# Reordering the pipeline drain: the closing slots' PE context and output products, and the DVE layer-norm steps

A Trainium2 kernel in raw Bass, reviewed for correctness before it was run.

## The reference

~~~python
import numpy as np
import jax
import jax.numpy as jnp
def _softmax(x, axis=-1):
    return jax.nn.softmax(x, axis=axis)
def _gelu(x):
    return jax.nn.gelu(x, approximate=True)
def _silu(x):
    return jax.nn.silu(x)
def _sigmoid(x):
    return jax.nn.sigmoid(x)
def _layernorm(x, axis=-1, eps=1e-05):
    m = jnp.mean(x, axis=axis, keepdims=True)
    v = jnp.var(x, axis=axis, keepdims=True)
    return (x - m) / jnp.sqrt(v + eps)
def _scatter_add(tgt, idx, src, axis=0):
    return tgt.at[idx].add(src)
def _segment_sum(src, seg, n):
    return jax.ops.segment_sum(src, seg, n)
kernel_name = 'mk_adj_resnorm_d1_adj_r2_cd9158'
def setup_inputs(seed: int=0):
    np.random.seed(seed)
    _w = jnp.asarray
    def _rec_inputs():
        import jax
        import jax.numpy as jnp
        _gk = jax.random.key(seed)
        x = -0.0001538 + 1 * jax.random.normal(jax.random.fold_in(_gk, 1), (32, 256, 384), jnp.float32)
        _w = (1.0 + jnp.arange(256, dtype=jnp.float32)) ** (-0.5)
        _w = _w / _w.mean()
        _pij = jnp.clip(0.0625 * _w[:, None] * _w[None, :], 0.0, 1.0)
        _a = jax.random.uniform(jax.random.fold_in(_gk, 2), (32, 256, 256)) < _pij
        _a = jnp.logical_or(_a, jnp.eye(256, dtype=bool))
        adj = _a
        return (x, adj)
    x, adj = _rec_inputs()
    def _L0_gnn_setup():
        import jax, jax.numpy as jnp
        import numpy as np
        B, S, H = (4, 1024, 384)
        NUM_HEADS = 6
        HEAD_SIZE = H // NUM_HEADS
        NEG = -9000000000000000.0
        def _heads(x):
            b, s, _ = x.shape
            return x.reshape(b, s, NUM_HEADS, HEAD_SIZE).transpose(0, 2, 1, 3)
        key = jax.random.key(seed)
        ks = jax.random.split(key, 10)
        seq_inputs = jax.random.normal(ks[0], (B, S, H), dtype=jnp.float32)
        gm = jax.random.randint(ks[1], (B, S, S), 0, 2) > 0
        graph_mask = gm | jnp.eye(S, dtype=bool)[None]
        sc = 1.0 / np.sqrt(H)
        Wq = jax.random.normal(ks[2], (H, H), dtype=jnp.float32) * sc
        bq = jnp.zeros((H,), dtype=jnp.float32)
        Wk = jax.random.normal(ks[3], (H, H), dtype=jnp.float32) * sc
        bk = jnp.zeros((H,), dtype=jnp.float32)
        Wv = jax.random.normal(ks[4], (H, H), dtype=jnp.float32) * sc
        bv = jnp.zeros((H,), dtype=jnp.float32)
        Wf = jax.random.normal(ks[5], (H, H), dtype=jnp.float32) * sc
        bf = jnp.zeros((H,), dtype=jnp.float32)
        return {'seq_inputs': seq_inputs, 'Wq': Wq, 'bq': bq, 'Wk': Wk, 'bk': bk, 'Wv': Wv, 'bv': bv, 'Wf': Wf, 'bf': bf, 'graph_mask': graph_mask}
    _L0_gnn_all = _L0_gnn_setup()
    _L0_gnn_in = {k: v for k, v in _L0_gnn_all.items() if k in ('Wq', 'bq', 'Wk', 'bk', 'Wv', 'bv', 'Wf', 'bf')}
    del _L0_gnn_all
    return {'x': x, 'adj': adj, 'L0_gnn_Wq': _L0_gnn_in['Wq'], 'L0_gnn_bq': _L0_gnn_in['bq'], 'L0_gnn_Wk': _L0_gnn_in['Wk'], 'L0_gnn_bk': _L0_gnn_in['bk'], 'L0_gnn_Wv': _L0_gnn_in['Wv'], 'L0_gnn_bv': _L0_gnn_in['bv'], 'L0_gnn_Wf': _L0_gnn_in['Wf'], 'L0_gnn_bf': _L0_gnn_in['bf']}
def reference(x, adj, L0_gnn_Wq, L0_gnn_bq, L0_gnn_Wk, L0_gnn_bk, L0_gnn_Wv, L0_gnn_bv, L0_gnn_Wf, L0_gnn_bf):
    import jax
    import jax.numpy as jnp
    def _L0_gnn_ref(seq_inputs, Wq, bq, Wk, bk, Wv, bv, Wf, bf, graph_mask):
        import jax, jax.numpy as jnp
        import numpy as np
        B, S, H = (4, 1024, 384)
        NUM_HEADS = 6
        HEAD_SIZE = H // NUM_HEADS
        NEG = -9000000000000000.0
        def _heads(x):
            b, s, _ = x.shape
            return x.reshape(b, s, NUM_HEADS, HEAD_SIZE).transpose(0, 2, 1, 3)
        q = _heads(seq_inputs @ Wq + bq)
        k = _heads(seq_inputs @ Wk + bk)
        v = _heads(seq_inputs @ Wv + bv)
        scores = jnp.einsum('bhqd,bhkd->bhqk', q, k) / np.sqrt(HEAD_SIZE)
        bias = jnp.where(graph_mask, 0.0, NEG)[:, None]
        probs = jax.nn.softmax(scores + bias, axis=-1)
        ctx = jnp.einsum('bhqk,bhkd->bhqd', probs, v)
        ctx = ctx.transpose(0, 2, 1, 3).reshape(seq_inputs.shape[0], seq_inputs.shape[1], H)
        return ctx @ Wf + bf
    x = _layernorm(x + _L0_gnn_ref(x, L0_gnn_Wq, L0_gnn_bq, L0_gnn_Wk, L0_gnn_bk, L0_gnn_Wv, L0_gnn_bv, L0_gnn_Wf, L0_gnn_bf, adj), axis=-1)
    return x
_drawn_inputs = setup_inputs
def setup_inputs(seed=0):
    import zlib
    import numpy as np
    out = dict(_drawn_inputs(seed))
    spreads = {'L0_gnn_bq': (0.0, 0.276),
     'L0_gnn_bk': (0.0, 0.8),
     'L0_gnn_bv': (0.0, 0.1),
     'L0_gnn_bf': (0.0, 0.1)}
    factors = {}
    for name, (base, spread) in spreads.items():
        noise = np.random.default_rng([zlib.crc32(name.encode()), seed]).standard_normal(out[name].shape)
        drawn = base * np.exp(spread * noise) if base else spread * noise
        out[name] = jnp.asarray(drawn.astype(out[name].dtype))
    for name, factor in factors.items():
        out[name] = (out[name] * factor).astype(out[name].dtype)
    return out
~~~

## The kernel before

This version passed the check below.

~~~python
from contextlib import ExitStack
import numpy as np
import concourse.bass as bass
from concourse import mybir
from concourse.alu_op_type import AluOpType as ALU
F32 = mybir.dt.float32
F32R = mybir.dt.float32r
BF16 = mybir.dt.bfloat16
U8 = mybir.dt.uint8
ACT = mybir.ActivationFunctionType
P = 128
B, T, H = 32, 256, 384
HEADS = 6
D = H // HEADS
C = H // P
J = T // P
SCALE = 1.0 / float(np.sqrt(D))
NEG = -9000000000000000.0
LEAST_START = 3.0e38
EPS = 1e-5
WARMING = 14
LAST = B + 1
LOOP = (4, 30)
FIRST, OTHERS, ALL = slice(0, P), slice(P, H), slice(0, H)
PARTS = [("q", FIRST), ("k", FIRST), ("q", OTHERS), ("k", OTHERS), ("v", ALL), ("f", ALL)]
def build(nc, xT, x, adj, wq, wk, wv, wf, bias_cols, bf, eye, out):
    with ExitStack() as ctx:
        def sb(name, shape, dt=F32):
            return ctx.enter_context(nc.sbuf_tensor(name, shape, dt))
        def pair(name, shape, dt=F32):
            return [sb(f"{name}{i}", shape, dt) for i in range(2)]
        def bank(name):
            return ctx.enter_context(nc.psum_tensor(name, [P, 512], F32))
        def sem(name):
            return ctx.enter_context(nc.semaphore(name))
        def sems(name, n):
            return [sem(f"{name}{i}") for i in range(n)]
        w_raw = {k: sb(f"w{k}_raw", [P, C, H]) for k in "qkvf"}
        w_hi = {k: sb(f"w{k}_hi", [P, C, H], F32R) for k in "qkvf"}
        w_lo = {k: sb(f"w{k}_lo", [P, C, H], F32R) for k in "qkvf"}
        ident = sb("ident", [P, P])
        bcol = sb("bcol", [P, 3, C])
        bv_rep = sb("bv_rep", [P, C, P])
        bf_rows = sb("bf_rows", [P, H])
        shift = sb("shift", [P, H])
        xT_raw = pair("xT_raw", [P, C, T])
        xT_hi = pair("xT_hi", [P, C, T], F32R)
        xT_lo = pair("xT_lo", [P, C, T], F32R)
        resid = pair("resid", [P, J, H])
        adj_in = pair("adj_in", [P, J, T], U8)
        mask = pair("mask", [P, J, T], BF16)
        q_stack = pair("q_stack", [P, HEADS, T], F32R)
        k_high2 = pair("k_high2", [P, HEADS, T], F32R)
        k_low0 = pair("k_low0", [P, HEADS, T], F32R)
        v = pair("v", [P, J, H])
        probs = pair("probs", [P, HEADS, J, T])
        least = pair("least", [P, HEADS, J])
        total = pair("total", [P, HEADS, J])
        inv = pair("inv", [P, HEADS, J])
        probsT = sb("probsT", [P, HEADS, J, T])
        ctx_hi = pair("ctx_hi", [P, C, T], F32R)
        ctx_lo = pair("ctx_lo", [P, C, T], F32R)
        y = pair("y", [P, J, H])
        stats = sb("stats", [P, J, 6])
        mean_var = sb("mean_var", [P, J, 2])
        var_eps = sb("var_eps", [P, J])
        minus_half = sb("minus_half", [P, 1])
        rstd = sb("rstd", [P, J])
        bank_a, bank_b = bank("bank_a"), bank("bank_b")
        bank_s = [bank(f"bank_s{i}") for i in range(2)]
        bank_t = [bank(f"bank_t{i}") for i in range(2)]
        bank_c = [bank(f"bank_c{i}") for i in range(2)]
        O_BANK, V_BANK = [bank_b, bank_a], [bank_a, bank_b]
        def q_bank(n, c):
            if isinstance(n, int) and n < 2:
                return [bank_a, bank_t[0], bank_c[0]][c]
            return bank_a if isinstance(n, int) and n == 2 else [bank_a, bank_b, bank_a][c]
        def k_bank(n, c):
            if isinstance(n, int) and n < 2:
                return [bank_b, bank_t[1], bank_t[0]][c]
            return bank_b if isinstance(n, int) and n == 2 else [bank_a, bank_b, bank_b][c]
        w_in = sems("w_in", len(PARTS))
        w_hi_done, qk_lo_done, vf_lo_done = sem("w_hi_done"), sem("qk_lo_done"), sem("vf_lo_done")
        bcol_in = sem("bcol_in")
        small_in = sem("small_in")
        zeros_done, half_done = sem("zeros_done"), sem("half_done")
        bv_rep_done, shift_mm, shift_done = sem("bv_rep_done"), sem("shift_mm"), sem("shift_done")
        xT_in, x_in, adj_done_in = sems("xT_in", 2), sems("x_in", 2), sems("adj_in_done", 2)
        stored = sems("stored", 2)
        q_mm, k_mm, v_mm = sems("q_mm", C), sems("k_mm", C), sems("v_mm", J)
        s_mm, t_mm = sems("s_mm", HEADS), sems("t_mm", HEADS)
        c_mm, o_mm = sems("c_mm", C), sems("o_mm", J)
        q_hi_done, k_hi_done = sems("q_hi_done", C), sems("k_hi_done", C)
        exp_done, probsT_done = sems("exp_done", HEADS), sems("probsT_done", HEADS)
        ctx_hi_done, v_done = sems("ctx_hi_done", C), sems("v_done", J)
        x_hi_done, mask_done = sem("x_hi_done"), sem("mask_done")
        masked = sems("masked", HEADS)
        inv_done = sems("inv_done", HEADS)
        q_lo_done, k_lo_done, k_twice = sems("q_lo_done", C), sems("k_lo_done", C), sems("k_twice", C)
        ctx_lo_done = sems("ctx_lo_done", C)
        y_done, stats_done, mean_done = sems("y_done", J), sems("stats_done", J), sems("mean_done", J)
        var_done, normed = sems("var_done", J), sems("normed", J)
        x_lo_done, resid_done = sem("x_lo_done"), sem("resid_done")
        probs_done = sems("probs_done", HEADS)
        rstd_done = sems("rstd_done", J)
        def wait(engine, semaphore, batches, apart=False):
            if apart and not isinstance(batches, int):
                engine.wait_ge(small_in, 32)
            if not isinstance(batches, int) or batches > 0:
                engine.wait_ge(semaphore, batches)
        def dmas(n, par):
            return n * 8 + (16 - 8 * par)
        def slots(engine, slot, closing_slot):
            for s in range(LOOP[0]):
                slot(s, s % 2, s + 1)
            with engine.Fori(LOOP[0] + 1, LOOP[1], 2) as odd:
                slot(odd - 1, 0, odd)
                slot(odd, 1, odd + 1)
            for s in range(LOOP[1], B - 1):
                slot(s, s % 2, s + 1)
            for s in range(B - 1, LAST + 1):
                closing_slot(s, s % 2)
        def within(s, ahead):
            return not isinstance(s, int) or 0 <= s + ahead < B
        dram = {"q": wq, "k": wk, "v": wv, "f": wf}
        block = ctx.enter_context(nc.Block())
        @block.sync
        def _(sp):
            def load_xT(n, par):
                wait(sp, x_lo_done, n - 1, apart=True)
                sp.dma_start(xT_raw[par][:], xT[bass.ds(n, 1)].rearrange("b p c t -> p (b c) t")
                             ).then_inc(xT_in[par], 16)
            def load_adj(n, par):
                wait(sp, mask_done, n - 1, apart=True)
                sp.dma_start(adj_in[par][:], adj[bass.ds(n, 1)].rearrange("b p j t -> p (b j) t")
                             ).then_inc(adj_done_in[par], 16)
            def load_w(i):
                k, cols = PARTS[i]
                sp.dma_start(w_raw[k][:, :, cols], dram[k].rearrange("(c p) n -> p c n", p=P)[:, :, cols]
                             ).then_inc(w_in[i], 16)
            def slot(s, par, after):
                if within(s, 2):
                    load_xT(s + 2, par)
                    load_adj(s + 2, par)
                if within(s, 0):
                    wait(sp, y_done[J - 1], s - 1, apart=True)
                    sp.dma_start(resid[par][:], x[bass.ds(s, 1)].rearrange("b (j p) d -> p (b j) d", p=P)
                                 ).then_inc(x_in[par], 16)
                if within(s, -2):
                    wait(sp, normed[J - 1], s - 1, apart=True)
                    sp.dma_start(out[bass.ds(s - 2, 1)].rearrange("b (j p) d -> p (b j) d", p=P), y[par][:]
                                 ).then_inc(stored[par], 16)
            load_w(0)
            load_xT(0, 0)
            load_w(1)
            sp.dma_start(bcol[:], bias_cols).then_inc(bcol_in, 16)
            load_w(2)
            load_w(3)
            sp.dma_start(ident[:], eye).then_inc(small_in, 16)
            sp.dma_start(bf_rows[:], bf.to_broadcast((P, H))).then_inc(small_in, 16)
            load_w(4)
            load_xT(1, 1)
            load_adj(0, 0)
            load_w(5)
            load_adj(1, 1)
            slots(sp, slot, lambda s, par: slot(s, par, s + 1))
            for par in range(2):
                sp.wait_ge(stored[par], 16 * (B // 2))
        @block.tensor
        def _(pe):
            def product3(o, *three, gates=None):
                ops = ([(i, c) for c in range(C) for i in range(3)] if gates is None else
                       [(i, c) for i in range(3) for c in range(C)])
                for n, (i, c) in enumerate(ops):
                    if gates is not None and c == 0:
                        pe.wait_ge(*gates[i])
                    last = pe.matmul(o, *three[i](c), start=(n == 0), stop=(n == len(ops) - 1))
                return last
            def project(k, bank, c, par, gates=None):
                cols = slice(c * P, (c + 1) * P)
                return product3(bank[:, 0:T],
                                lambda i: (w_hi[k][:, i, cols], xT_hi[par][:, i, :]),
                                lambda i: (w_lo[k][:, i, cols], xT_hi[par][:, i, :]),
                                lambda i: (w_hi[k][:, i, cols], xT_lo[par][:, i, :]), gates=gates)
            def project_v(j, par, gates=None):
                rows = slice(j * P, (j + 1) * P)
                return product3(V_BANK[j][:, 0:H],
                                lambda i: (xT_hi[par][:, i, rows], w_hi["v"][:, i, :]),
                                lambda i: (xT_lo[par][:, i, rows], w_hi["v"][:, i, :]),
                                lambda i: (xT_hi[par][:, i, rows], w_lo["v"][:, i, :]), gates=gates)
            def scores(s, h, par):
                if h % 2 == 0:
                    wait(pe, q_lo_done[h // 2], s + 1)
                    wait(pe, k_twice[h // 2], s + 1)
                    wait(pe, k_lo_done[h // 2], s + 1)
                wait(pe, masked[(h - 2) % HEADS], s + 1 if h >= 2 else s)
                for j in range(J):
                    o = bank_s[h % 2][:, j * T:(j + 1) * T]
                    q = q_stack[par][:, h, j * P:(j + 1) * P]
                    pe.matmul(o, q, k_high2[par][:, h, :], start=True, stop=False)
                    last = pe.matmul(o, q, k_low0[par][:, h, :], start=False, stop=True)
                last.then_inc(s_mm[h], 1)
            def transposes(n, h, par):
                wait(pe, probs_done[h], n + 1)
                wait(pe, probsT_done[(h - 2) % HEADS], n + 1 if h >= 2 else n)
                for kc in range(J):
                    for j in range(J):
                        last = pe.transpose(bank_t[h % 2][:, kc * T + j * P:kc * T + (j + 1) * P],
                                            probs[par][:, h, j, kc * P:(kc + 1) * P], ident[:])
                last.then_inc(t_mm[h], 1)
            def context(n, c, par):
                if c == 0:
                    wait(pe, v_done[J - 1], n + 1)
                wait(pe, probsT_done[2 * c], n + 1)
                wait(pe, probsT_done[2 * c + 1], n + 1)
                wait(pe, ctx_lo_done[(2, 1, 0)[c]], n + 1 if c == 2 else n)
                for kc in range(J):
                    for e in range(2):
                        h = 2 * c + e
                        last = pe.matmul(bank_c[c % 2][e * D:(e + 1) * D, 0:T],
                                         v[par][:, kc, h * D:(h + 1) * D], probsT[:, h, kc, :],
                                         start=(kc == 0), stop=(kc == J - 1))
                last.then_inc(c_mm[c], 1)
            def out_product(n, j, par):
                rows = slice(j * P, (j + 1) * P)
                if j == 0:
                    wait(pe, ctx_lo_done[C - 1], n + 1)
                product3(O_BANK[j][:, 0:H],
                         lambda i: (ctx_hi[par][:, i, rows], w_hi["f"][:, i, :]),
                         lambda i: (ctx_hi[par][:, i, rows], w_lo["f"][:, i, :]),
                         lambda i: (ctx_lo[par][:, i, rows], w_hi["f"][:, i, :])).then_inc(o_mm[j], 1)
            def shift_product():
                pe.wait_ge(bv_rep_done, 1)
                pe.wait_ge(w_in[5], 16)
                for i in range(C):
                    last = pe.matmul(bank_c[1][:, 0:H], bv_rep[:, i, :], w_raw["f"][:, i, :],
                                     start=(i == 0), stop=(i == C - 1))
                last.then_inc(shift_mm, 1)
            def opening():
                pe.wait_ge(zeros_done, 1)
                for i in range(WARMING):
                    pe.matmul(bank_s[0][:, 0:T], k_low0[0][:, 0, 0:P], k_low0[0][:, 0, :], start=True, stop=True)
                pe.wait_ge(w_hi_done, 1)
                project("q", q_bank(0, 0), 0, 0, gates=[(x_hi_done, 1), (qk_lo_done, 1), (x_lo_done, 1)]
                        ).then_inc(q_mm[0], 1)
                pe.wait_ge(qk_lo_done, 2)
                project("k", k_bank(0, 0), 0, 0).then_inc(k_mm[0], 1)
                for c in range(1, C):
                    if c == 1:
                        pe.wait_ge(qk_lo_done, 3)
                    project("q", q_bank(0, c), c, 0).then_inc(q_mm[c], 1)
                    if c == 1:
                        pe.wait_ge(qk_lo_done, 4)
                    if c == 2:
                        pe.wait_ge(q_lo_done[1], 1)
                    project("k", k_bank(0, c), c, 0).then_inc(k_mm[c], 1)
                pe.wait_ge(q_lo_done[0], 1)
                project_v(0, 0, gates=[(w_hi_done, 5), (x_lo_done, 1), (vf_lo_done, 1)]).then_inc(v_mm[0], 1)
                pe.wait_ge(k_lo_done[0], 1)
                project_v(1, 0).then_inc(v_mm[1], 1)
            def slot(s, par, after):
                score, attend, outs = (within(s, a) for a in (0, -1, -2))
                old = 1 - par
                for c in range(C):
                    scores(s, 2 * c, par)
                    if c == 0:
                        wait(pe, x_lo_done, s + 2)
                    if c == 0:
                        wait(pe, v_done[0], s + 1)
                    elif outs:
                        wait(pe, y_done[c - 1], s - 1)
                    elif attend:
                        wait(pe, q_lo_done[c - 1], s + 2)
                    elif c == 1:
                        wait(pe, k_lo_done[2], s + 1)
                    else:
                        wait(pe, q_lo_done[2], s + 1)
                    project("q", q_bank(s + 1, c), c, old).then_inc(q_mm[c], 1)
                    if attend:
                        if c == 0 and not outs:
                            wait(pe, k_lo_done[2], s + 1)
                        transposes(s - 1, 2 * c, old)
                    if outs and c < J:
                        wait(pe, (v_done[1], k_lo_done[0])[c], (s + 1, s + 2)[c])
                        if isinstance(s, int) and s == 2 and c == 0:
                            pe.wait_ge(vf_lo_done, 2)
                        out_product(s - 2, c, par)
                    scores(s, 2 * c + 1, par)
                    if attend:
                        transposes(s - 1, 2 * c + 1, old)
                    if outs and c < J:
                        wait(pe, q_lo_done[c], s + 2)
                    elif c == 0:
                        wait(pe, v_done[1], s + 1)
                    elif attend:
                        wait(pe, k_lo_done[c - 1], s + 2)
                    elif c == 1:
                        wait(pe, k_lo_done[1], s + 1)
                    else:
                        wait(pe, q_lo_done[1], s + 2)
                    project("k", k_bank(s + 1, c), c, old).then_inc(k_mm[c], 1)
                    if attend:
                        context(s - 1, c, old)
                if not attend:
                    shift_product()
                wait(pe, q_lo_done[2 if attend else 0], s + 2)
                project_v(0, old).then_inc(v_mm[0], 1)
                wait(pe, k_lo_done[2 if attend else 0], s + 2)
                project_v(1, old).then_inc(v_mm[1], 1)
            def closing_slot(s, par):
                score, attend, outs = (within(s, a) for a in (0, -1, -2))
                old = 1 - par
                for c in range(C):
                    for h in (2 * c, 2 * c + 1):
                        if score:
                            scores(s, h, par)
                        if attend:
                            transposes(s - 1, h, old)
                    if c == 0:
                        if s == B - 1:
                            wait(pe, v_done[1], B)
                        else:
                            wait(pe, y_done[0], s - 2)
                        out_product(s - 2, 0, par)
                    elif attend:
                        context(s - 1, c - 1, old)
                if attend:
                    context(s - 1, C - 1, old)
                if s == B - 1:
                    wait(pe, v_done[0], B)
                else:
                    wait(pe, y_done[1], s - 2)
                out_product(s - 2, 1, par)
            opening()
            pe.wait_ge(small_in, 32)
            slots(pe, slot, closing_slot)
        @block.scalar
        def _(act):
            def high(i):
                k, cols = PARTS[i]
                act.wait_ge(w_in[i], 16)
                act.copy(w_hi[k][:, :, cols], w_raw[k][:, :, cols]).then_inc(w_hi_done, 1)
            def exps(s, h, par):
                wait(act, masked[h], s + 1)
                for j in range(J):
                    e = act.activation(probs[par][:, h, j, :], probs[par][:, h, j, :], ACT.Exp,
                                       bias=least[par][:, h, j:j + 1], scale=-1.0,
                                       accum_out=total[par][:, h, j:j + 1])
                e.then_inc(exp_done[h], 1)
            def q_high(n, c, par):
                wait(act, q_mm[c], n + 1)
                for e in range(2):
                    rows = slice(e * D, (e + 1) * D)
                    a = act.activation(q_stack[par][rows, 2 * c + e, :], q_bank(n, c)[rows, 0:T],
                                       ACT.Identity, bias=bcol[rows, 0, c:c + 1])
                a.then_inc(q_hi_done[c], 1)
            def k_high(n, c, par):
                wait(act, k_mm[c], n + 1)
                for e in range(2):
                    rows = slice(e * D, (e + 1) * D)
                    a = act.activation(k_high2[par][rows, 2 * c + e, :], k_bank(n, c)[rows, 0:T],
                                       ACT.Identity, bias=bcol[rows, 1, c:c + 1])
                a.then_inc(k_hi_done[c], 1)
            def copy_probsT(n, h):
                wait(act, t_mm[h], n + 1)
                wait(act, c_mm[h // 2], n)
                act.copy(probsT[:, h], bank_t[h % 2][:].rearrange("p (k t) -> p k t", k=J)
                         ).then_inc(probsT_done[h], 1)
            def ctx_high(n, c, par):
                wait(act, c_mm[c], n + 1)
                wait(act, o_mm[J - 1], n - 1)
                act.copy(ctx_hi[par][:, c, :], bank_c[c % 2][:, 0:T]).then_inc(ctx_hi_done[c], 1)
            def copy_v(n, j, par):
                wait(act, v_mm[j], n + 1)
                wait(act, c_mm[C - 1], n - 1)
                act.copy(v[par][:, j, :], V_BANK[j][:, 0:H]).then_inc(v_done[j], 1)
            def opening():
                for i in range(4):
                    high(i)
                act.wait_ge(bcol_in, 16)
                q_high(0, 0, 0)
                k_high(0, 0, 0)
                q_high(0, 1, 0)
                high(4)
                k_high(0, 1, 0)
                q_high(0, 2, 0)
                k_high(0, 2, 0)
                high(5)
                for j in range(J):
                    copy_v(0, j, 0)
            def slot(s, par, after):
                attend, outs = within(s, -1), within(s, -2)
                old = 1 - par
                for c in range(J):
                    q_high(s + 1, c, old)
                    if outs or not attend:
                        exps(s, 2 * c, par)
                    if attend:
                        copy_probsT(s - 1, 2 * c)
                        copy_probsT(s - 1, 2 * c + 1)
                    if attend and not outs:
                        exps(s, 2 * c, par)
                    k_high(s + 1, c, old)
                    exps(s, 2 * c + 1, par)
                    if attend:
                        ctx_high(s - 1, c, old)
                q_high(s + 1, 2, old)
                if attend:
                    copy_probsT(s - 1, 4)
                    copy_probsT(s - 1, 5)
                k_high(s + 1, 2, old)
                if attend:
                    ctx_high(s - 1, 2, old)
                for j in range(J):
                    exps(s, 4 + j, par)
                    copy_v(s + 1, j, old)
            def closing_slot(s, par):
                score, attend = within(s, 0), within(s, -1)
                for c in range(C):
                    for h in (2 * c, 2 * c + 1):
                        if score:
                            exps(s, h, par)
                        if attend:
                            copy_probsT(s - 1, h)
                    if attend and c > 0:
                        ctx_high(s - 1, c - 1, 1 - par)
                if attend:
                    ctx_high(s - 1, C - 1, 1 - par)
            opening()
            slots(act, slot, closing_slot)
        @block.vector
        def _(dve):
            def low(i):
                k, cols = PARTS[i]
                dve.wait_ge(w_hi_done, i + 1)
                dve.tensor_tensor(w_lo[k][:, :, cols], w_raw[k][:, :, cols], w_hi[k][:, :, cols].bitcast(F32),
                                  ALU.subtract).then_inc(qk_lo_done, 1)
            def x_high(n, par):
                dve.wait_ge(xT_in[par], dmas(n, par))
                dve.tensor_copy(xT_hi[par][:], xT_raw[par][:]).then_inc(x_hi_done, 1)
            def make_mask(n, par):
                dve.wait_ge(adj_done_in[par], dmas(n, par))
                dve.tensor_scalar(mask[par][:], adj_in[par][:], 1.0, -NEG / SCALE, ALU.subtract, ALU.mult
                                  ).then_inc(mask_done, 1)
            def mask_scores(after, h, par):
                wait(dve, s_mm[h], after, apart=True)
                if h == 0:
                    wait(dve, mask_done, after)
                for j in range(J):
                    m = dve.tensor_tensor_reduce(probs[par][:, h, j, :], bank_s[h % 2][:, j * T:(j + 1) * T],
                                                 mask[par][:, j, :], -SCALE, LEAST_START, ALU.add, ALU.min,
                                                 least[par][:, h, j:j + 1])
                m.then_inc(masked[h], 1)
            def invert(s, h, par):
                wait(dve, exp_done[h], s + 1)
                dve.reciprocal(inv[par][:, h, :], total[par][:, h, :]).then_inc(inv_done[h], 1)
            def q_low(n, c, par):
                wait(dve, q_hi_done[c], n + 1)
                for e in range(2):
                    rows, other = slice(e * D, (e + 1) * D), slice((1 - e) * D, (2 - e) * D)
                    o = dve.scalar_tensor_tensor(q_stack[par][other, 2 * c + e, :], q_bank(n, c)[rows, 0:T],
                                                 bcol[rows, 0, c:c + 1],
                                                 q_stack[par][rows, 2 * c + e, :].bitcast(F32),
                                                 ALU.add, ALU.subtract)
                o.then_inc(q_lo_done[c], 1)
            def k_low(n, c, par):
                wait(dve, k_hi_done[c], n + 1)
                for e in range(2):
                    rows = slice(e * D, (e + 1) * D)
                    o = dve.scalar_tensor_tensor(k_low0[par][rows, 2 * c + e, :], k_bank(n, c)[rows, 0:T],
                                                 bcol[rows, 1, c:c + 1],
                                                 k_high2[par][rows, 2 * c + e, :].bitcast(F32),
                                                 ALU.add, ALU.subtract)
                o.then_inc(k_lo_done[c], 1)
            def k_copy(c, par):
                for e in range(2):
                    rows, other = slice(e * D, (e + 1) * D), slice((1 - e) * D, (2 - e) * D)
                    o = dve.tensor_copy(k_high2[par][other, 2 * c + e, :], k_high2[par][rows, 2 * c + e, :])
                o.then_inc(k_twice[c], 1)
            def ctx_low(n, c, par):
                wait(dve, ctx_hi_done[c], n + 1)
                dve.tensor_tensor(ctx_lo[par][:, c, :], bank_c[c % 2][:, 0:T], ctx_hi[par][:, c, :].bitcast(F32),
                                  ALU.subtract).then_inc(ctx_lo_done[c], 1)
            def add_resid(n, j, par):
                wait(dve, o_mm[j], n + 1)
                if j == 0:
                    wait(dve, resid_done, n + 1)
                    if not isinstance(n, int) or n >= 2:
                        dve.wait_ge(stored[par], dmas(n - 2, par))
                dve.tensor_tensor(y[par][:, j, :], O_BANK[j][:, 0:H], resid[par][:, j, :], ALU.add
                                  ).then_inc(y_done[j], 1)
            def row_stats(n, j, par):
                wait(dve, y_done[j], n + 1)
                dve.bn_stats(stats[:, j, :], y[par][:, j, :]).then_inc(stats_done[j], 1)
            def mean_and_var(n, j):
                wait(dve, stats_done[j], n + 1, apart=True)
                dve.bn_aggr(mean_var[:, j, :], stats[:, j, :]).then_inc(mean_done[j], 1)
            def add_eps(n, j):
                wait(dve, mean_done[j], n + 1)
                dve.tensor_scalar(var_eps[:, j:j + 1], mean_var[:, j, 1:2], EPS, None, ALU.add
                                  ).then_inc(var_done[j], 1)
            def normalise(n, j, par):
                wait(dve, rstd_done[j], n + 1)
                dve.tensor_scalar(y[par][:, j, :], y[par][:, j, :], mean_var[:, j, 0:1], rstd[:, j:j + 1],
                                  ALU.subtract, ALU.mult).then_inc(normed[j], 1)
            def finish_pair(s, c, old):
                k_copy(c, old)
                if within(s, -1):
                    ctx_low(s - 1, c, old)
            def layer_norm(n, j, par):
                row_stats(n, j, par)
                mean_and_var(n, j)
                add_eps(n, j)
            def opening():
                x_high(0, 0)
                low(0)
                dve.wait_ge(x_hi_done, 1)
                dve.tensor_tensor(xT_lo[0][:], xT_raw[0][:], xT_hi[0][:].bitcast(F32), ALU.subtract
                                  ).then_inc(x_lo_done, 1)
                for i in range(1, 4):
                    low(i)
                dve.wait_ge(zeros_done, 2)
                q_low(0, 0, 0)
                k_low(0, 0, 0)
                k_copy(0, 0)
                q_low(0, 1, 0)
                k_low(0, 1, 0)
                k_copy(1, 0)
                x_high(1, 1)
                q_low(0, 2, 0)
                k_low(0, 2, 0)
                make_mask(0, 0)
                k_copy(2, 0)
                dve.tensor_copy(bv_rep[:], bcol[:, 2, :].unsqueeze(2).to_broadcast((P, C, P))
                                ).then_inc(bv_rep_done, 1)
            def slot(s, par, after):
                attend, outs = within(s, -1), within(s, -2)
                old = 1 - par
                if attend:
                    invert(s - 1, HEADS - 1, old)
                for c in range(C):
                    out_now = outs and c < J
                    mask_scores(after, 2 * c, par)
                    if c == 0 and within(s, 2):
                        x_high(s + 2, par)
                    if c > 0:
                        finish_pair(s, c - 1, old)
                        invert(s, 2 * c - 1, par)
                    q_low(s + 1, c, old)
                    if c < 2:
                        invert(s, 2 * c, par)
                    if outs and c == 1:
                        normalise(s - 2, 0, par)
                    if out_now:
                        add_resid(s - 2, c, par)
                    mask_scores(after, 2 * c + 1, par)
                    if out_now:
                        layer_norm(s - 2, c, par)
                    k_low(s + 1, c, old)
                    if outs and c == 2:
                        normalise(s - 2, 1, par)
                    if c == 2:
                        make_mask(s + 1, old)
                        invert(s, 2 * c, par)
                finish_pair(s, C - 1, old)
                if not attend:
                    dve.wait_ge(shift_mm, 1)
                    dve.tensor_tensor(shift[:], bank_c[1][:, 0:H], bf_rows[:], ALU.add).then_inc(shift_done, 1)
            def closing_slot(s, par):
                old = 1 - par
                if s == B - 1:
                    invert(s - 1, HEADS - 1, old)
                    for h in range(HEADS):
                        mask_scores(s + 1, h, par)
                        if h > 0:
                            invert(s, h - 1, par)
                        if h == 3:
                            add_resid(s - 2, 0, par)
                            layer_norm(s - 2, 0, par)
                        if h == 4:
                            ctx_low(s - 1, 0, old)
                    normalise(s - 2, 0, par)
                    ctx_low(s - 1, 1, old)
                    invert(s, HEADS - 1, par)
                    ctx_low(s - 1, 2, old)
                    add_resid(s - 2, 1, par)
                    layer_norm(s - 2, 1, par)
                elif s == B:
                    add_resid(s - 2, 0, par)
                    layer_norm(s - 2, 0, par)
                    normalise(s - 3, 1, old)
                    ctx_low(s - 1, 0, old)
                    normalise(s - 2, 0, par)
                    ctx_low(s - 1, 1, old)
                    ctx_low(s - 1, 2, old)
                    add_resid(s - 2, 1, par)
                    layer_norm(s - 2, 1, par)
                else:
                    add_resid(s - 2, 0, par)
                    layer_norm(s - 2, 0, par)
                    normalise(s - 3, 1, old)
                    add_resid(s - 2, 1, par)
                    layer_norm(s - 2, 1, par)
                    for j in range(J):
                        normalise(s - 2, j, par)
            opening()
            slots(dve, slot, closing_slot)
        @block.gpsimd
        def _(pool):
            def x_low(n, par):
                wait(pool, x_hi_done, n + 1)
                pool.tensor_tensor(xT_lo[par][:], xT_raw[par][:], xT_hi[par][:].bitcast(F32), ALU.subtract
                                   ).then_inc(x_lo_done, 1)
            def low(i):
                k, cols = PARTS[i]
                pool.wait_ge(w_hi_done, i + 1)
                pool.tensor_tensor(w_lo[k][:, :, cols], w_raw[k][:, :, cols], w_hi[k][:, :, cols].bitcast(F32),
                                   ALU.subtract).then_inc(vf_lo_done, 1)
            def add_shift(n, par):
                pool.wait_ge(x_in[par], dmas(n, par))
                pool.tensor_tensor(resid[par][:], resid[par][:],
                                   shift[:].unsqueeze(1).to_broadcast((P, J, H)), ALU.add
                                   ).then_inc(resid_done, 1)
            def divide(s, h, par):
                wait(pool, inv_done[h], s + 1)
                pool.tensor_tensor(probs[par][:, h], probs[par][:, h],
                                   inv[par][:, h, :].unsqueeze(2).to_broadcast((P, J, T)), ALU.mult
                                   ).then_inc(probs_done[h], 1)
            def inv_std(n, j):
                wait(pool, var_done[j], n + 1)
                pool.tensor_tensor(rstd[:, j:j + 1], var_eps[:, j:j + 1], minus_half[:], ALU.pow
                                   ).then_inc(rstd_done[j], 1)
            def slot(s, par, after):
                if within(s, -1):
                    divide(s - 1, HEADS - 1, 1 - par)
                for h in range(HEADS - 1):
                    if within(s, -2) and h in (1, 3):
                        inv_std(s - 2, h // 2)
                    divide(s, h, par)
                    if h == 0 and within(s, -1):
                        if isinstance(s, int) and s == 1:
                            pool.wait_ge(shift_done, 1)
                        add_shift(s - 1, 1 - par)
                    if h == 2 and within(s, 2):
                        x_low(s + 2, par)
            def closing_slot(s, par):
                if within(s, -1):
                    divide(s - 1, HEADS - 1, 1 - par)
                    add_shift(s - 1, 1 - par)
                for h in range(HEADS - 1):
                    if within(s, 0):
                        divide(s, h, par)
                    if h == 1:
                        inv_std(s - 2, 0)
                inv_std(s - 2, 1)
            pool.memset(minus_half[:], -0.5).then_inc(half_done, 1)
            for par in range(2):
                pool.memset(k_low0[par][:].bitcast(F32), 0.0).then_inc(zeros_done, 1)
            pool.wait_ge(half_done, 1)
            low(4)
            x_low(1, 1)
            low(5)
            slots(pool, slot, closing_slot)
_SHAPE = (B, T, H)
def kernel(x, adj, L0_gnn_Wq, L0_gnn_bq, L0_gnn_Wk, L0_gnn_bk, L0_gnn_Wv, L0_gnn_bv, L0_gnn_Wf, L0_gnn_bf):
    import concourse.bacc as bacc
    from concourse.bass_utils import run_bass_kernel_spmd
    x = np.asarray(x)
    cols = [np.asarray(b).reshape(C, P).T for b in (L0_gnn_bq, L0_gnn_bk, L0_gnn_bv)]
    arrays = {
        "xT": x.reshape(B, T, C, P).transpose(0, 3, 2, 1),
        "x": x,
        "adj": np.asarray(adj).reshape(B, J, P, T).transpose(0, 2, 1, 3),
        "wq": np.asarray(L0_gnn_Wq), "wk": np.asarray(L0_gnn_Wk),
        "wv": np.asarray(L0_gnn_Wv), "wf": np.asarray(L0_gnn_Wf),
        "bias_cols": np.stack(cols, axis=1),
        "bf": np.asarray(L0_gnn_bf).reshape(1, H),
        "eye": np.eye(P, dtype=np.float32),
    }
    arrays = {k: np.ascontiguousarray(a) for k, a in arrays.items()}
    nc = bacc.Bacc("TRN2", target_bir_lowering=False, num_devices=1)
    args = [nc.dram_tensor(f"{k}_dram", a.shape, mybir.dt.from_np(a.dtype), kind="ExternalInput").ap()
            for k, a in arrays.items()]
    out = nc.dram_tensor("out_dram", _SHAPE, F32, kind="ExternalOutput").ap()
    build(nc, *args, out)
    r = run_bass_kernel_spmd(nc, [{f"{k}_dram": a for k, a in arrays.items()}], core_ids=[0])
    return r.results[0]["out_dram"]
~~~

## The change

The change shortens the tail after the last batch has entered the pipeline. In slot 31 the tensor engine issues the second half of batch 29's output product before the last context product of batch 30, so the residual add and row statistics can start sooner. On the vector engine `layer_norm` is split, and an independent `ctx_low` or `normalise` is placed between `row_stats` and `mean_and_var` to fill the wait for the statistics. Arithmetic and semaphores stay the same; only the order changes.

~~~diff
--- before.py
+++ after.py
@@ -323,15 +323,17 @@
                             wait(pe, y_done[0], s - 2)
                         out_product(s - 2, 0, par)
                     elif attend:
                         context(s - 1, c - 1, old)
-                if attend:
+                if s == B:
                     context(s - 1, C - 1, old)
                 if s == B - 1:
                     wait(pe, v_done[0], B)
                 else:
                     wait(pe, y_done[1], s - 2)
                 out_product(s - 2, 1, par)
+                if s == B - 1:
+                    context(s - 1, C - 1, old)
             opening()
             pe.wait_ge(small_in, 32)
             slots(pe, slot, closing_slot)
         @block.scalar
@@ -581,11 +583,13 @@
                             ctx_low(s - 1, 0, old)
                     normalise(s - 2, 0, par)
                     ctx_low(s - 1, 1, old)
                     invert(s, HEADS - 1, par)
+                    add_resid(s - 2, 1, par)
+                    row_stats(s - 2, 1, par)
                     ctx_low(s - 1, 2, old)
-                    add_resid(s - 2, 1, par)
-                    layer_norm(s - 2, 1, par)
+                    mean_and_var(s - 2, 1)
+                    add_eps(s - 2, 1)
                 elif s == B:
                     add_resid(s - 2, 0, par)
                     layer_norm(s - 2, 0, par)
                     normalise(s - 3, 1, old)
@@ -597,11 +601,13 @@
                     layer_norm(s - 2, 1, par)
                 else:
                     add_resid(s - 2, 0, par)
                     layer_norm(s - 2, 0, par)
+                    add_resid(s - 2, 1, par)
+                    row_stats(s - 2, 1, par)
                     normalise(s - 3, 1, old)
-                    add_resid(s - 2, 1, par)
-                    layer_norm(s - 2, 1, par)
+                    mean_and_var(s - 2, 1)
+                    add_eps(s - 2, 1)
                     for j in range(J):
                         normalise(s - 2, j, par)
             opening()
             slots(dve, slot, closing_slot)
~~~

## The check

The check is the build for the chip, then a run in the instruction-level simulator with its race detector on. The run must end, and the outputs must be finite and agree with the reference within bounds. The ways it can end:

A. it passes
B. a data race: two accesses to the same memory (SBUF, PSUM or DRAM) that nothing orders, a PSUM bank conflict among them
C. a semaphore race: a wait that different increments can meet, or an increment or clear that is not ordered with a wait and can change what the wait sees
D. deadlock or hang: instructions wait on each other for ever, whether the build finds the cycle, the simulator stops, or the run times out
E. NaN or inf turns up in an output or on the way
F. wrong values: finite, but they differ from the reference by more than the check allows
G. a read of memory that was never written or still holds another tile's data, or an access out of bounds
H. the build refuses the kernel: no space, an operand or instruction that the hardware rules do not allow, or a check of the builder such as low-precision accumulation
I. the chip stops the program with an error

## The review, before the run

With `B = 32`, `closing_slot` runs for s = 31, 32 and 33. `attend` holds for 31 and 32 only, so `if s == B` plus the trailing `if s == B - 1` still issue `context(s - 1, C - 1, old)` once per attending slot. Every semaphore receives the same number of increments as before.

**PE, s = 31.** `out_product(29, 1)` now precedes `context(30, 2)`.
- The product writes `bank_a`. `wait(pe, v_done[0], B)` puts it after the copy of `project_v(0)`, the last user of that bank in slot 30.
- Its inputs are complete, because `out_product(29, 0)` already waited for `ctx_lo_done[2]` >= 30.
- `context(30, 2)` writes `bank_c[0]` and still waits for `ctx_lo_done[0]` >= 31, so both readers of `context(30, 0)` are finished.
- The next writer of `bank_a` is `out_product(30, 1)`. It waits for `y_done[1]` >= 30, which `add_resid(29, 1)` supplies.

**Deadlock, s = 31.** DVE now waits for `o_mm[1]` >= 30 before `ctx_low(30, 2)`. PE reaches that product after `context(30, 1)`, which needs only `probsT_done` and `ctx_lo_done[1]` >= 30. `context(30, 2)` needs `ctx_low(30, 0)`, which ran at h == 4. ACT's `ctx_high(30, 2)` follows from `c_mm[2]`. No cycle. In s = 32, `out_product(30, 0)` needs `ctx_lo_done[2]` >= 31, which DVE reaches at the end of slot 31.

**Deadlock, s = 33.** `add_resid(31, 1)` and `row_stats(31, 1)` now stand before `normalise(30, 1)`.
- SP holds the store of batch 30 until `normed[1]` >= 31. `add_resid(31, 0)` needs `stored[1]` >= 29*8+8 = 240, which is the store of batch 29, so there is no loop.
- The load of x[31] comes before the store of batch 29 in SP's order.
- `out_product(31, 1)` needs `y_done[1]` >= 31, from slot 32.

**Single-buffered statistics.**
- `stats[:, 1]`: `row_stats(31, 1)` overwrites what `mean_and_var(30, 1)` read. `add_eps(30, 1)` already made DVE wait for `mean_done[1]` >= 31. Safe. The same argument covers batch 29 in s = 31.
- `var_eps[:, 1]`: `add_eps(31, 1)` follows `normalise(30, 1)`, whose `rstd_done[1]` >= 31 wait proves that Pool has read the old value. Safe.
- `rstd[:, 1]`: Pool's `inv_std(31, 1)` waits for `var_done[1]` >= 32, raised by an instruction after `normalise(30, 1)` on DVE. The kernel already relies on a later increment covering earlier instructions, as in `k_copy`, where only the second copy increments. Safe.
- `mean_var[:, 1]`: `normalise(30, 1)` reads `mean_var[:, j, 0:1]`, and the next DVE instruction, `mean_and_var(31, 1)`, overwrites it. This is the doubtful place.

Previously `add_resid(31, 1)` and `row_stats(31, 1)` came after that `normalise`, so the `stats_done[1]` >= 32 wait proved it finished. Now that increment comes from before the `normalise`, and only DVE program order protects the pair.

It is a write after a read on one in-order engine. The Trainium skill's VectorE page gives same-engine read-after-write as the measured hazard, and says the next op normally starts only once the pipe empties. The aggregate's write therefore should not overtake the earlier scalar read. A detector that demands a semaphore for this direction too would report it. No unguarded same-engine pair of this kind was found elsewhere in the kernel to settle the point.

In s = 31 the pair is guarded: `normalise(28, 1)` ran in slot 30, and `row_stats(29, 1)` comes after it.

**Same-engine reads after writes.** `row_stats` still waits for `y_done`, `mean_and_var` for `stats_done`, `add_eps` for `mean_done`, and `normalise` for `rstd_done`. Splitting `layer_norm` drops none of these.

**Build, shapes, numerics.** No new instruction, operand, tile or dtype appears. Values match the earlier version if the order holds.

Least trust: `normalise(s - 3, 1, old)` directly followed by `mean_and_var(s - 2, 1)` in s = 33.

Chances: A 0.59, B 0.34, C 0.01, D 0.03, E 0.00, F 0.02, G 0.00, H 0.01, I 0.00.

Forecast: A

## The result

The version failed with a data race.

~~~text
RaceCondition: Single-core race (core 0)
WRITE(mean_var) without proper synchronization with prior op READ(mean_var) which is DVE instruction #2019, but this WRITE is only synchronized with DVE instructions through #2018.
Prior Instruction I-3128 : DVE TensorScalarPtr wait:S[rstd_done1]>=31 out=[dt.float32@y0_set+384:[[768, 128], [1, 384]]] in=[dt.float32@y0_set+384:[[768, 128], [1, 384]], dt.float32@mean_var_set+2:[[4, 128], [1, 1]], dt.float32@rstd_set+1:[[2, 128], [1, 1]]] op0=AluOpType.subtract reverse0=False op1=AluOpType.mult reverse1=False apply_transpose=False is_tensor_scalar_addr=False is_scalar_tensor_tensor=False is_tensor_tensor_scan=False negate_second_output=False  update:S[normed1]++1
Current Instruction I-3130 : DVE BNStatsAggregate wait:S[stats_done1]>=32 out=[dt.float32@mean_var_set+2:[[4, 128], [1, 2]]] in=[dt.float32@stats_set+6:[[12, 128], [1, 6]]]  update:S[mean_done1]++1
~~~

## The repair

A later version passed the same check. Against the failing version:

~~~diff
--- before.py
+++ after.py
@@ -601,12 +601,12 @@
                     layer_norm(s - 2, 1, par)
                 else:
                     add_resid(s - 2, 0, par)
-                    layer_norm(s - 2, 0, par)
+                    row_stats(s - 2, 0, par)
+                    normalise(s - 3, 1, old)
+                    mean_and_var(s - 2, 0)
+                    add_eps(s - 2, 0)
                     add_resid(s - 2, 1, par)
-                    row_stats(s - 2, 1, par)
-                    normalise(s - 3, 1, old)
-                    mean_and_var(s - 2, 1)
-                    add_eps(s - 2, 1)
+                    layer_norm(s - 2, 1, par)
                     for j in range(J):
                         normalise(s - 2, j, par)
             opening()
~~~

## Why

The fault is in the `else` branch of the DVE closing slot, which runs at s = 33:

~~~python
row_stats(s - 2, 1, par)
normalise(s - 3, 1, old)
mean_and_var(s - 2, 1)
~~~

`mean_var` has one buffer, so batches 30 and 31 share its j = 1 columns. `normalise(30, 1)` reads `mean_var[:, j, 0:1]`. The next DVE instruction in code order, `mean_and_var(31, 1)`, overwrites `mean_var[:, j, :]`.

The report fits this pair by count. The prior instruction waits for `rstd_done1` >= 31, and `normalise` waits for n + 1, so n = 30. It works on `y0_set+384`, which is `y[0]`, j = 1, and batch 30 has parity 0. The current instruction waits for `stats_done1` >= 32, so it is `mean_and_var(31, 1)`. Both name column 2 of `mean_var_set`, the mean of j = 1.

`stats_done[1]` rises once per batch, so `row_stats(31, 1)` raises it to 32. That instruction stands just before `normalise(30, 1)`. It is therefore taken to be #2018, and the normalise is #2019. A wait on that increment covers DVE instructions up to #2018 and leaves out the reader, which is what the message says. The detector does not accept DVE program order for this write after read.

In the passing version before the change, `normalise(s - 3, 1, old)` came ahead of `add_resid` and the whole of `layer_norm(s - 2, 1, par)`. The increment awaited by `mean_and_var(31, 1)` then came from an instruction after the normalise, and so covered it. The waits themselves are unchanged. Moving the row statistics up moved the increment to the wrong side of the reader.

The repair moves `normalise(s - 3, 1, old)` up between `row_stats(s - 2, 0, par)` and `mean_and_var(s - 2, 0)`. It also restores `layer_norm(s - 2, 1, par)` as a unit after `add_resid(s - 2, 1, par)`. `row_stats(31, 1)` is again later than the normalise, so the wait for 32 covers the read. This is a real ordering, so it cures the fault.

The instruction now right behind the normalise, `mean_and_var(31, 0)`, writes the j = 0 columns, which `normalise(30, 1)` does not read. Their last reader, `normalise(30, 0)`, ran in slot 32, before `row_stats(31, 0)`, and the wait on `stats_done[0]` covers it.

Splitting the j = 0 `layer_norm` is not needed for the cure. It keeps an independent instruction in the gap after a `row_stats`. A smaller cure would be `wait(dve, normed[1], s - 2)` before the failing `mean_and_var` (not run).

The PE reorder and the DVE split at s = 31 have nothing to do with the fault. The repair leaves them in place and passes. At s = 31 the instruction in the gap is `ctx_low(30, 2)`, which does not touch `mean_var`. `normalise(28, 1)` came a slot earlier than `row_stats(29, 1)`.

The runs do not show what values the failing order would have given, nor whether either order is faster.

## On a chip

Not settled. The Trainium skill's page "VectorE: DVE Perf Modes" gives measured stale data between same-engine instructions only for a read after a write. It also says that a next instruction that is not held starts early, so nothing shown proves this write after a read either safe or harmful. If the aggregate did land first, rows of batch 30 could be centred on means of batch 31's rows.

## The review in hindsight

The review found the exact pair, worked out that the awaited increment now comes from before the `normalise`, and named that place as deserving the least trust. It then forecast A, with 0.34 on B.

The step that misled the forecast, though the run does not show it false on a chip, is "The aggregate's write therefore should not overtake the earlier scalar read." It answers a question about the chip, while the check asks whether the race detector sees an ordering. The review did say that a detector demanding a semaphore for this direction would report the pair, yet its odds favoured one that accepts program order within DVE, and nothing shown supported that.

The code leaned the other way. The review wrote "No unguarded same-engine pair of this kind was found elsewhere in the kernel to settle the point." A kernel that passes with every such pair covered gives no support for leaving one bare. The nearest analogue is guarded too: `row_stats(31, 1)` overwrites the `stats` that `mean_and_var(30, 1)` read, and it follows the wait on `mean_done` in `add_eps(30, 1)`.

The chip argument was also partial. The VectorE page adds that a next instruction that is not held starts earlier. All operands of this pair start at partition 0, so by the page's model no quadrant difference within the pair holds the second one back.

## What to carry to other kernels

When an instruction is moved across another on the same engine, recheck every buffer that one reads and a later one overwrites, single-buffered tiles first. Where the reader is a compute instruction and no explicit drain stands between the two, find the semaphore increment that the overwriting instruction has waited for, and check that it comes from the reader itself, from a compute instruction behind it on that engine, or from another engine that had by then waited for such an increment; where the reader is a DMA, a wait for that DMA's own full completion increment serves. A wait can keep its text and value and still stop covering a read, because its increment has moved ahead of the reader. In this check's race detector, program order on DVE did not stand in for that wait.
